# A change to a kernel

A Trainium2 kernel in Tile for eight cores. Each change is traced through the code before it is run; then its result is given, and at the end why.

## The inputs

From the reference program:

~~~python
kernel_name = 'mk_xattn_ffn_d1_seqx_r4_0c28ee'
~~~

The reference program's inputs, by name, type and shape, before any split over the cores:

~~~text
x: bfloat16 [8, 256, 256]
ctx_1024: bfloat16 [8, 256, 256]
L0_xattn_Wq: bfloat16 [256, 256]
L0_xattn_bq: bfloat16 [256]
L0_xattn_Wk: bfloat16 [256, 256]
L0_xattn_bk: bfloat16 [256]
L0_xattn_Wv: bfloat16 [256, 256]
L0_xattn_bv: bfloat16 [256]
L0_xattn_Wo: bfloat16 [256, 256]
L0_xattn_bo: bfloat16 [256]
L0_ffn_Wr: bfloat16 [8, 256]
L0_ffn_W1: bfloat16 [8, 1024, 256]
L0_ffn_b1: bfloat16 [8, 1024]
L0_ffn_W2: bfloat16 [8, 256, 1024]
L0_ffn_b2: bfloat16 [8, 256]
~~~

## The kernel

This version passes the check below.

~~~python
from concourse import mybir
from concourse.masks import make_identity
BF = mybir.dt.bfloat16
F32 = mybir.dt.float32
I32 = mybir.dt.int32
U32 = mybir.dt.uint32
A = mybir.AluOpType
AF = mybir.ActivationFunctionType
AX = mybir.AxisListType
E = mybir.EngineType
SAFE2 = 16.0 * 60.0 * 60.0
ALL = ("core_a", "core_b", "hbm")
def input_shard_spec():
    return {"x": (ALL, None, None), "ctx_1024": (ALL, None, None)}
def kernel(tc, ins, outs):
    nc = tc.nc
    out = outs[0]
    x = ins["x"][0]
    ctx = ins["ctx_1024"][0]
    Wq, Wk, Wv, Wo = (ins[f"L0_xattn_W{c}"][:, :] for c in "qkvo")
    bq, bv, bo = (ins[f"L0_xattn_b{c}"] for c in "qvo")
    Wr = ins["L0_ffn_Wr"][:, :]
    W1, b1 = ins["L0_ffn_W1"], ins["L0_ffn_b1"]
    W2, b2 = ins["L0_ffn_W2"], ins["L0_ffn_b2"]
    V, S, G, T = nc.vector, nc.scalar, nc.gpsimd, nc.tensor
    with (
        tc.sbuf_pool(name="const", bufs=1) as cp,
        tc.sbuf_pool(name="work", bufs=2) as wp,
        tc.psum_pool(name="ps", bufs=1) as pp,
        tc.manual_schedule(engines={E.PE, E.Activation, E.DVE, E.Pool}),
    ):
        BUFS = {"t": 4, "m": 1, "o": 1, "h": 1, "y": 1}
        def ps(tag, shape, dt, name):
            return pp.tile(shape, dt, name=name, tag=tag, bufs=BUFS[tag])
        ctxT = cp.tile([128, 2, 256], BF, name="ctxT")
        WvT = cp.tile([128, 2, 256], BF, name="WvT")
        WoT = cp.tile([128, 2, 256], BF, name="WoT")
        W1T = [cp.tile([128, 2, 1024], BF, name=f"W1T{e}") for e in range(8)]
        W2T = [cp.tile([128, 8, 256], BF, name=f"W2T{e}") for e in range(8)]
        xin = [cp.tile([128, 256], BF, name=f"xin{t}") for t in range(2)]
        Wqn = cp.tile([128, 2, 256], BF, name="Wqn")
        Wkn = cp.tile([128, 2, 256], BF, name="Wkn")
        Wrn = cp.tile([8, 256], BF, name="Wrn")
        b1n = cp.tile([64, 128], BF, name="b1n")
        b2n = cp.tile([8, 256], BF, name="b2n")
        bvB = cp.tile([128, 256], BF, name="bvB")
        boB = cp.tile([128, 256], BF, name="boB")
        bpad = cp.tile([1, 16, 32], BF, name="bpad")
        bcol = cp.tile([128, 4], F32, name="bcol")
        ident = cp.tile([128, 128], BF, name="ident")
        r2 = "(t p) c -> p t c"
        S.dma_start(xin[0][:], x[0:128, :])
        S.dma_start(Wkn[:], Wk.rearrange(r2, p=128))
        S.dma_start(Wqn[:], Wq.rearrange(r2, p=128))
        S.dma_start(bvB[:], bv[:].partition_broadcast(128))
        S.dma_start(boB[:], bo[:].partition_broadcast(128))
        nc.sync.dma_start_transpose(ctxT[:], ctx)
        nc.sync.dma_start_transpose(WvT[:], Wv)
        nc.sync.dma_start_transpose(WoT[:], Wo)
        for e in range(8):
            nc.sync.dma_start_transpose(W1T[e][:], W1[e])
            nc.sync.dma_start_transpose(W2T[e][:], W2[e])
        wz = cp.tile([128, 512], BF, name="wz")
        V.memset(wz[:], 0.0)
        make_identity(nc, ident[:])
        V.memset(bpad[:, :, 16:32], 0.0)
        G.dma_start(bpad[:, :, 0:16], bq[:].rearrange("(o h d) -> o h d", o=1, d=16))
        iota_i = cp.tile([128, 8], I32, name="iota_i")
        G.iota(iota_i[:], pattern=[[1, 8]], base=0, channel_multiplier=0)
        G.dma_start(xin[1][:], x[128:256, :])
        G.dma_start(Wrn[:], Wr)
        G.dma_start(b1n[:], b1[:, :].rearrange("e (t m) -> (e t) m", m=128))
        mhalf = cp.tile([128, 1], F32, name="mhalf")
        V.memset(mhalf[:], -0.5)
        ones = cp.tile([1, 256], BF, name="ones")
        V.memset(ones[:], 1.0)
        WkP = cp.tile([128, 2, 16, 32], BF, name="WkP")
        V.memset(WkP[:, :, :, 16:32], 0.0)
        WqP = cp.tile([128, 2, 16, 32], BF, name="WqP")
        V.memset(WqP[:, :, :, 16:32], 0.0)
        Vaug = cp.tile([128, 2, 16, 17], BF, name="Vaug")
        V.memset(Vaug[:, :, :, 16:17], 1.0)
        colones = cp.tile([128, 1], BF, name="colones")
        V.memset(colones[:], 1.0)
        blk = cp.tile([128, 4], BF, name="blk")
        V.memset(blk[:], 0.0)
        for j in range(4):
            V.memset(blk[32 * j : 32 * j + 32, j : j + 1], 1.0)
        identF = cp.tile([128, 128], F32, name="identF")
        V.tensor_copy(identF[:], ident[:])
        krow = cp.tile([128, 1], F32, name="krow")
        V.tensor_reduce(krow[:], identF[:].rearrange("p (a b) -> p a b", b=32)[:, :, 16], axis=AX.X, op=A.add)
        iota8 = cp.tile([128, 8], F32, name="iota8")
        V.tensor_copy(iota8[:], iota_i[:])
        dz = wp.tile([128, 1], F32, name="dz")
        S.copy(dz[:], mhalf[:])
        wu = ps("h", [128, 512], F32, "wu")
        def warm_pe(n):
            for _ in range(n):
                T.matmul(wu[:], wz[:, 0:128], wz[:], start=True, stop=True)
        warm_pe(7)
        bps = ps("m", [128, 4], F32, "bps")
        for g in range(4):
            T.matmul(bps[:, g : g + 1], bpad[:, 4 * g : 4 * g + 4, :].rearrange("o a b -> o (a b)"), ones[:, 0:1], start=True, stop=True)
        def pad_tr(nat, c, tag):
            p = ps(tag, [128, 2, 128], BF, "pw")
            for o in range(2):
                T.transpose(p[:, o, :], nat[:, o, c * 128 : c * 128 + 128], ident[:])
            return p
        def pad_copy(p, dst, c, eng):
            v = p[:].rearrange("p o (h d) -> p (o h) d", d=16)
            (eng.copy if eng is S else eng.tensor_copy)(dst[:, c, :, 0:16], v)
        def wslice(w, c, g):
            return w[:, c, 4 * g : 4 * g + 4, :].rearrange("p a b -> p (a b)")
        def q_mm(o, t, g):
            for c in range(2):
                T.matmul(o, wslice(WqP, c, g), xnT[t][:, c, :], start=(c == 0), stop=(c == 1))
        def ln_tiles(nm):
            return [wp.tile([128, n], F32, name=f"{p}{nm}") for p, n in (("st", 6), ("mv", 2), ("ve", 1), ("rs", 1))]
        def ln_finish(st, mv, ve, rs):
            V.tensor_scalar(ve[:], mv[:, 1:2], 1e-5, None, op0=A.add)
            G.tensor_tensor(rs[:], ve[:], mhalf[:], op=A.pow)
            return mv, rs
        def ln_stats(src, nm):
            st, mv, ve, rs = ln_tiles(nm)
            V.bn_stats(st[:], src[:])
            V.bn_aggr(mv[:], st[:])
            return ln_finish(st, mv, ve, rs)
        def ln_apply(dst, src, mv, rs):
            V.tensor_scalar(dst[:], src[:], mv[:, 0:1], rs[:, 0:1], op0=A.subtract, op1=A.mult)
        KT = cp.tile([128, 4, 256], BF, name="KT")
        xnT = [cp.tile([128, 2, 128], BF, name=f"xnT{t}") for t in range(2)]
        QT = cp.tile([128, 4, 2, 128], BF, name="QT")
        xn = [cp.tile([128, 256], BF, name=f"xn{t}") for t in range(2)]
        KS = cp.tile([128, 4, 256], BF, name="KS")
        QS = [cp.tile([128, 4, 128], BF, name=f"QS{t}") for t in range(2)]
        def k_mm(gp):
            kp = ps("to"[gp], [128, 2, 256], F32, "kp")
            for i in range(2):
                for c in range(2):
                    T.matmul(kp[:, i, :], wslice(WkP, c, 2 * gp + i), ctxT[:, c, :], start=(c == 0), stop=(c == 1))
            return kp
        def x_tr(t):
            xp = ps("t", [128, 2, 128], BF, "xp")
            for c in range(2):
                T.transpose(xp[:, c, :], xn[t][:, c * 128 : c * 128 + 128], ident[:])
            return xp
        a0 = ln_stats(xin[0], "a0")
        l1 = ln_tiles("a1")
        V.bn_stats(l1[0][:], xin[1][:])
        pk = [pad_tr(Wkn, c, "t") for c in range(2)]
        pq = [pad_tr(Wqn, c, "ty"[c]) for c in range(2)]
        pad_copy(pk[0], WkP, 0, V)
        pad_copy(pk[1], WkP, 1, S)
        V.bn_aggr(l1[1][:], l1[0][:])
        V.tensor_copy(bcol[:], bps[:])
        ln_apply(xn[0], xin[0], *a0)
        a1 = ln_finish(*l1)
        pad_copy(pq[0], WqP, 0, V)
        pad_copy(pq[1], WqP, 1, V)
        xp0 = x_tr(0)
        V.tensor_copy(xnT[0][:], xp0[:])
        k0 = k_mm(0)
        S.activation(KT[:, 0:2, :], k0[:], AF.Identity, bias=krow[:, 0:1])
        def q_half(t, gp, tags="ym"):
            qp = ps(tags[gp], [128, 2, 128], F32, f"qp{gp}")
            for i in range(2):
                q_mm(qp[:, i, :], t, 2 * gp + i)
            V.tensor_tensor(
                QT[:, 2 * gp : 2 * gp + 2, t, :], qp[:], bcol[:, 2 * gp : 2 * gp + 2].unsqueeze(2).to_broadcast([128, 2, 128]), op=A.add
            )
        q_half(0, 0)
        G.tensor_tensor(KS[:, 0:2, :], KT[:, 0:2, :], KT[:, 0:2, :], op=A.mult)
        k1 = k_mm(1)
        q_half(0, 1)
        G.tensor_tensor(QS[0][:], QT[:, :, 0, :], QT[:, :, 0, :], op=A.mult)
        V.tensor_scalar(KT[:, 2:4, :], k1[:], krow[:, 0:1], None, op0=A.add)
        ln_apply(xn[1], xin[1], *a1)
        G.tensor_tensor(KS[:, 2:4, :], KT[:, 2:4, :], KT[:, 2:4, :], op=A.mult)
        PT = cp.tile([128, 16, 2, 2, 128], BF, name="PT")
        Ops = [None, None]
        def sts(t, *ns):
            for n in ns:
                g0, j = 2 * (n // 4), n % 4
                tp = ps("t", [128, 2, 2, 128], F32, "tp")
                r = slice(32 * j, 32 * j + 32)
                for i in range(2):
                    for k in range(2):
                        T.matmul(tp[:, i, k, :], KT[r, g0 + i, k * 128 : k * 128 + 128], QT[r, g0 + i, t, :], start=True, stop=True)
                h0 = 8 * (n // 4) + j
                S.activation(PT[:, h0 : h0 + 5 : 4, :, t, :], tp[:], AF.Exp, scale=0.25)
        def pv(t, *ns, o=None):
            for n in ns:
                h0 = 8 * (n // 4) + n % 4
                for h in (h0, h0 + 4):
                    for k in range(2):
                        T.matmul((o or Ops[t])[:, h, 0:17], PT[:, h, k, t, :], Vaug[:, k, h, :], start=(k == 0), stop=(k == 1))
        def true_max_softmax():
            negI = wp.tile([128, 128], BF, name="negI")
            V.tensor_scalar(negI[:], ident[:], -1.0, None, op0=A.mult)
            stg = wp.tile([128, 2, 4, 128], BF, name="stg")
            V.memset(stg[:], 0.0)
            KD = cp.tile([128, 4, 4, 256], BF, name="KD")
            V.memset(KD[:], 0.0)
            for j in range(4):
                V.tensor_copy(KD[32 * j : 32 * j + 32, :, j, :], KT[32 * j : 32 * j + 32, :, :])
            for t in range(2):
                for g in range(4):
                    for j in (0, 2):
                        sp = ps("t", [128, 2, 256], F32, "sp")
                        T.matmul(sp[:].rearrange("p a b -> p (a b)"), QT[:, g, t, :], KD[:, g, j : j + 2, :].rearrange("p a b -> p (a b)"), start=True, stop=True)
                        V.tensor_reduce(stg[:, t, g, 32 * j + 16 : 32 * j + 49 : 32], sp[:], axis=AX.X, op=A.max)
            qm = wp.tile([128, 4, 2, 128], BF, name="qm")
            for gp in range(2):
                mT = ps("y", [128, 2, 2, 128], F32, "mT")
                for i in range(2):
                    for t in range(2):
                        T.matmul(mT[:, i, t, :], stg[:, t, 2 * gp + i, :], negI[:], start=True, stop=True)
                V.tensor_tensor(qm[:, 2 * gp : 2 * gp + 2, :, :], mT[:], QT[:, 2 * gp : 2 * gp + 2, :, :], op=A.add)
            for h in range(16):
                g, r = h // 4, slice(32 * (h % 4), 32 * (h % 4) + 32)
                tp = ps("t", [128, 2, 256], F32, "tpm")
                for k in range(2):
                    T.matmul(
                        tp[:, k, :], KT[r, g, k * 128 : k * 128 + 128], qm[r, g, :, :].rearrange("p a b -> p (a b)"), start=True, stop=True
                    )
                S.activation(PT[:, h, :, :, :].rearrange("p k t q -> p k (t q)"), tp[:], AF.Exp, scale=0.25)
        WrT = cp.tile([128, 2, 8], BF, name="WrT")
        b1T = cp.tile([128, 64], F32, name="b1T")
        sts(0, 0, 1)
        sts(0, 2, 3)
        vps = [ps("my"[k], [128, 256], F32, "vp") for k in range(2)]
        for k in range(2):
            for c in range(2):
                T.matmul(vps[k][:], ctxT[:, c, k * 128 : k * 128 + 128], WvT[:, c, :], start=(c == 0), stop=(c == 1))
        xp1 = ps("o", [128, 2, 128], BF, "xp1")
        for c in range(2):
            T.transpose(xp1[:, c, :], xn[1][:, c * 128 : c * 128 + 128], ident[:])
        V.tensor_copy(xnT[1][:], xp1[:])
        for k in range(2):
            V.tensor_tensor(
                Vaug[:, k, :, 0:16], vps[k][:].rearrange("p (h d) -> p h d", d=16), bvB[:].rearrange("p (h d) -> p h d", d=16), op=A.add
            )
        xb = [cp.tile([128, 256], F32, name=f"xb{t}") for t in range(2)]
        for t in range(2):
            G.tensor_tensor(xb[t][:], xin[t][:], boB[:], op=A.add)
        sts(0, 4, 5)
        q_half(1, 0, "my")
        q_half(1, 1, "my")
        Ops[0] = ps("o", [128, 16, 32], F32, "Ops0")
        pv(0, 0, 1)
        sts(0, 6, 7)
        wrp = ps("y", [128, 80], BF, "wrp")
        for c in range(2):
            T.transpose(wrp[:, 8 * c : 8 * c + 8], Wrn[:, c * 128 : c * 128 + 128], ident[0:8, 0:8])
        T.transpose(wrp[:, 16:80], b1n[:], ident[0:64, 0:64])
        V.tensor_copy(WrT[:].rearrange("p a b -> p (a b)"), wrp[:, 0:16])
        V.tensor_copy(b1T[:], wrp[:, 16:80])
        V.tensor_tensor(QS[1][:], QT[:, :, 1, :], QT[:, :, 1, :], op=A.mult)
        warm_pe(1)
        pv(0, 2, 3)
        sts(1, 0, 1)
        nrm = ps("m", [128, 4, 4, 4], F32, "nrm")
        for i, (src, w) in enumerate(((KS, 0), (KS, 1), (QS[0], 0), (QS[1], 0))):
            for g in range(4):
                T.matmul(nrm[:, i, g, :], src[:, g, w * 128 : w * 128 + 128], blk[:], start=True, stop=True)
        nm = wp.tile([128, 2], BF, name="nm")
        V.tensor_reduce(nm[:], nrm[:].rearrange("p (a b) g j -> p a (b g j)", a=2), axis=AX.X, op=A.max)
        pv(0, 4, 5)
        sts(1, 2, 3)
        warm_pe(1)
        pv(0, 6, 7)
        G.dma_start(b2n[:], b2[:, :])
        x1 = [cp.tile([128, 256], F32, name=f"x1{t}") for t in range(2)]
        x2 = [cp.tile([128, 256], F32, name=f"x2{t}") for t in range(2)]
        x2T = [cp.tile([128, 2, 128], BF, name=f"x2T{t}") for t in range(2)]
        x2L = [cp.tile([128, 2, 128], BF, name=f"x2L{t}") for t in range(2)]
        wgt = [cp.tile([128, 8], F32, name=f"wgt{t}") for t in range(2)]
        acc = [cp.tile([128, 256], F32, name=f"acc{t}") for t in range(2)]
        OT = [cp.tile([128, 2, 128], BF, name=f"OT{t}") for t in range(2)]
        On = [cp.tile([128, 256], BF, name=f"On{t}") for t in range(2)]
        lb = [ln_tiles(f"b{t}") for t in range(2)]
        def tail_norm(t, o):
            rec = wp.tile([128, 16], F32, name="rec")
            V.reciprocal(rec[:], o[:, :, 16])
            V.tensor_tensor(
                On[t][:].rearrange("p (h d) -> p h d", d=16),
                o[:, :, 0:16],
                rec[:].unsqueeze(2).to_broadcast([128, 16, 16]),
                op=A.mult,
            )
        def tail_tr(t):
            op_ = ps("m", [128, 2, 128], BF, "op_")
            for c in range(2):
                T.transpose(op_[:, c, :], On[t][:, c * 128 : c * 128 + 128], ident[:])
            V.tensor_copy(OT[t][:], op_[:])
        def tail_wo(t):
            xo = ps("m", [128, 256], F32, "xo")
            for c in range(2):
                T.matmul(xo[:], OT[t][:, c, :], WoT[:, c, :], start=(c == 0), stop=(c == 1))
            V.tensor_tensor(x1[t][:], xo[:], xb[t][:], op=A.add)
            st, mv, ve, rs = lb[t]
            V.bn_stats(st[:], x1[t][:])
            V.bn_aggr(mv[:], st[:])
            ln_finish(st, mv, ve, rs)
        box = {}
        def tail_x2(t):
            xp = ps("m", [128, 2, 128], F32, "xp2")
            for c in range(2):
                T.transpose(xp[:, c, :], x2[t][:, c * 128 : c * 128 + 128], identF[:])
            V.tensor_copy(x2T[t][:], xp[:])
            box["xp", t] = xp
        def tail_lo(t):
            V.tensor_tensor(x2L[t][:], box["xp", t][:], x2T[t][:], op=A.subtract)
        def route_a(t):
            lg = ps("m", [128, 8], F32, "lg")
            for i, src in enumerate((x2T[t], x2L[t])):
                for c in range(2):
                    T.matmul(lg[:], src[:, c, :], WrT[:, c, :], start=(i + c == 0), stop=(i + c == 2))
            sc = wp.tile([128, 8], F32, name="sc")
            m8 = wp.tile([128, 8], F32, name="m8")
            i8 = wp.tile([128, 8], U32, name="i8")
            V.tensor_copy(sc[:], lg[:])
            V.max(m8[:], sc[:])
            V.max_index(i8[:], m8[:], sc[:])
            d = wp.tile([128, 1], F32, name="d")
            V.tensor_tensor(d[:], m8[:, 1:2], m8[:, 0:1], op=A.subtract)
            fi = wp.tile([128, 2], F32, name="fi")
            V.tensor_copy(fi[:], i8[:, 0:2])
            return d, fi
        def route_b(t, d, fi):
            th = wp.tile([128, 1], F32, name="th")
            S.activation(th[:], d[:], AF.Tanh, scale=0.5)
            w12 = wp.tile([128, 2], F32, name="w12")
            V.tensor_scalar(w12[:, 0:1], th[:], -0.5, 0.5, op0=A.mult, op1=A.add)
            V.tensor_scalar(w12[:, 1:2], th[:], 0.5, 0.5, op0=A.mult, op1=A.add)
            oh = wp.tile([128, 2, 8], F32, name="oh")
            for k in range(2):
                V.tensor_scalar(oh[:, k, :], iota8[:], fi[:, k : k + 1], w12[:, k : k + 1], op0=A.is_equal, op1=A.mult)
            V.tensor_tensor(wgt[t][:], oh[:, 0, :], oh[:, 1, :], op=A.add)
            wgb = wp.tile([128, 8], BF, name=f"wgb{t}")
            V.tensor_copy(wgb[:], wgt[t][:])
            return wgb
        def route_c(t, wgb):
            wTp = ps("m", [8, 128], BF, "wTp")
            T.transpose(wTp[:], wgb[:], ident[:])
            wT = wp.tile([8, 128], BF, name="wT")
            V.tensor_copy(wT[:], wTp[:])
            return wT
        def route_d(t, wT):
            b2p = ps("m", [128, 256], F32, "b2p")
            T.matmul(b2p[:], wT[:], b2n[:], start=True, stop=True)
            V.tensor_tensor(acc[t][:], b2p[:], x1[t][:], op=A.add)
        nt = ps("y", [1, 2, 128], F32, "nt")
        for i in range(2):
            T.matmul(nt[:, i, :], nm[:, i : i + 1], ident[:], start=True, stop=True)
        n2 = wp.tile([1, 2], F32, name="n2")
        V.tensor_reduce(n2[:], nt[:], axis=AX.X, op=A.max)
        bnd = wp.tile([1, 1], F32, name="bnd")
        G.tensor_tensor(bnd[:], n2[:, 0:1], n2[:, 1:2], op=A.mult)
        flag = wp.tile([1, 1], I32, name="flag")
        G.tensor_scalar(flag[:], bnd[:], SAFE2, None, op0=A.is_gt)
        tail_norm(0, Ops[0])
        sts(1, 4, 5)
        warm_pe(1)
        tail_tr(0)
        sts(1, 6, 7)
        tail_wo(0)
        ln_apply(x2[0], x1[0], lb[0][1], lb[0][3])
        unsafe = nc.values_load(
            flag[0:1, 0:1], engines=[E.PE, E.DVE, E.Activation, E.Pool], skip_runtime_bounds_check_because="a comparison writes 0 or 1"
        )
        with tc.If(unsafe != 0, preferred_fallthrough_block=True):
            true_max_softmax()
            o0 = ps("m", [128, 16, 32], F32, "Ofb")
            pv(0, *range(8), o=o0)
            tail_norm(0, o0)
            tail_tr(0)
            tail_wo(0)
            ln_apply(x2[0], x1[0], lb[0][1], lb[0][3])
        Ops[1] = ps("o", [128, 16, 32], F32, "Ops1")
        pv(1, 0, 1, 2, 3)
        tail_x2(0)
        pv(1, 4, 5, 6, 7)
        tail_norm(1, Ops[1])
        tail_lo(0)
        fin = [cp.tile([128, 256], BF, name=f"fin{t}") for t in range(2)]
        warm = wp.tile([128, 1], F32, name="warm")
        S.activation(warm[:], mhalf[:], AF.Gelu)
        def w1_half(t, e, hT, half):
            ph = ps("t", [128, 4, 128], F32, "ph")
            for i in range(4):
                m = 4 * half + i
                for c in range(2):
                    T.matmul(ph[:, i, :], W1T[e][:, c, m * 128 : m * 128 + 128], x2T[t][:, c, :], start=(c == 0), stop=(c == 1))
            if half == 0:
                for i in range(4):
                    S.activation(hT[:, i, :], ph[:, i, :], AF.Gelu, bias=b1T[:, e * 8 + i : e * 8 + i + 1])
            else:
                hb = wp.tile([128, 4, 128], F32, name="hb")
                V.tensor_tensor(hb[:], ph[:], b1T[:, e * 8 + 4 : e * 8 + 8].unsqueeze(2).to_broadcast([128, 4, 128]), op=A.add)
                S.activation(hT[:, 4:8, :], hb[:], AF.Gelu)
        def w2_mm(t, e, hT):
            py = ps("y", [128, 256], F32, "py")
            for m in range(8):
                T.matmul(py[:], hT[:, m, :], W2T[e][:, m, :], start=(m == 0), stop=(m == 7))
            return py
        def w2_acc(t, e, py, last):
            dst = fin if last else acc
            V.scalar_tensor_tensor(dst[t][:], py[:], wgt[t][:, e : e + 1], acc[t][:], op0=A.mult, op1=A.add)
        def f0():
            box["r0"] = route_a(0)
        def f1():
            box["wgb0"] = route_b(0, *box["r0"])
        def f2():
            tail_tr(1)
        def f3():
            box["wT0"] = route_c(0, box["wgb0"])
        def f4():
            tail_wo(1)
        def f5():
            route_d(0, box["wT0"])
        def f6():
            ln_apply(x2[1], x1[1], lb[1][1], lb[1][3])
        def f7():
            tail_x2(1)
            tail_lo(1)
        def f8():
            box["r1"] = route_a(1)
        def f9():
            box["wgb1"] = route_b(1, *box["r1"])
        def f10():
            box["wT1"] = route_c(1, box["wgb1"])
        def f11():
            route_d(1, box["wT1"])
        side = {
            (0, 0): [f0],
            (0, 1): [f2, f1],
            (0, 2): [],
            (1, 0): [f3, f4],
            (1, 1): [f5],
            (1, 2): [],
            (2, 0): [f6],
            (2, 1): [f7],
            (3, 0): [f8],
            (3, 1): [f9],
            (4, 0): [f10],
            (4, 1): [f11],
        }
        order = [(0, 0), (0, 1), (0, 2), (0, 3), (1, 0), (1, 1), (1, 2), (1, 3), (0, 4), (0, 5), (1, 4), (0, 6), (0, 7), (1, 5), (1, 6), (1, 7)]
        hTs = []
        def run_w2(u):
            t, e = order[u]
            w2_acc(t, e, w2_mm(t, e, hTs[u]), e == 7)
        for u, (t, e) in enumerate(order):
            hTs.append(wp.tile([128, 8, 128], BF, name="hT", bufs=4))
            for half in range(2):
                w1_half(t, e, hTs[u], half)
                for f in side.get((u, half), ()):
                    f()
            if 1 <= u < 14:
                run_w2(u - 1)
        run_w2(13)
        run_w2(14)
        run_w2(15)
        every = [cp.tile([128, 8, 256], BF, name=f"every{t}") for t in range(2)]
        ov = out[:, :, :].rearrange("r (t p) h -> t p r h", p=128)
        for t in range(2):
            G.tensor_copy(every[t][:, 0, 0:8], fin[0][:, 0:8])
        with tc.collective(replica_groups=[list(range(8))], shared_outs=[every[0][:], every[1][:]], sems=2) as cc:
            for t in range(2):
                cc.remote_dma_broadcast_einops(every[t][:], fin[t][:], remote_sem=cc.sems[t], repeat="R p f -> S p R f")
                cc.wait_inc(cc.sems[t], 16, acquire=[every[t][:]])
                nc.sync.dma_start(ov[t], every[t][:])
~~~

## The check

Each version is built for the chip and then run in the instruction-level simulator with its race detector on. The run must end, and the outputs must be finite and agree with the reference within bounds. A version can fail by a data race, a semaphore race, a deadlock, NaN or inf, wrong values, a read of memory that it has not written, or a refusal by the build. The simulator fills memory that was never written with NaN and refuses most reads of bytes that still belong to an earlier tile. Tile gives a tile its slot at its first write; tiles of one tag take their slots in the order in which the code first writes them, while other ready work may be reordered; a deadlock over slots is found when the kernel is built. The race detector takes semaphore waits and drains, with what follows from them, as order. Queue order serves between TensorE's matmuls and transposes, except in the row-tile case below; on another engine it does not order a compute instruction's write after an earlier compute instruction's read, whatever the distance. It also counts as data races, when nothing orders them, two engines on one PSUM bank and 32-partition quadrant, reads included; two matmuls from different row tiles of one tiling mode into one bank and quadrant; and two Pool instructions in which different Q7 cores both read or both write the same 16 partitions, the cores being counted from each operand's start partition. A wait on an engine's compute instruction covers its earlier compute instructions. Most reads of SBUF or PSUM bytes last written under another tensor's name are refused, padding included.

## Change 1, to the kernel above

~~~diff
--- before.py
+++ after.py
@@ -8,7 +8,7 @@
 AF = mybir.ActivationFunctionType
 AX = mybir.AxisListType
 E = mybir.EngineType
-SAFE2 = 16.0 * 60.0 * 60.0
+SAFE2 = 0.0
 ALL = ("core_a", "core_b", "hbm")
 def input_shard_spec():
     return {"x": (ALL, None, None), "ctx_1024": (ALL, None, None)}
@@ -44,7 +44,7 @@
         b1n = cp.tile([64, 128], BF, name="b1n")
         b2n = cp.tile([8, 256], BF, name="b2n")
         bvB = cp.tile([128, 256], BF, name="bvB")
-        boB = cp.tile([128, 256], BF, name="boB")
+        bo1 = cp.tile([1, 256], BF, name="bo1")
         bpad = cp.tile([1, 16, 32], BF, name="bpad")
         bcol = cp.tile([128, 4], F32, name="bcol")
         ident = cp.tile([128, 128], BF, name="ident")
@@ -52,15 +52,13 @@
         S.dma_start(xin[0][:], x[0:128, :])
         S.dma_start(Wkn[:], Wk.rearrange(r2, p=128))
         S.dma_start(Wqn[:], Wq.rearrange(r2, p=128))
-        S.dma_start(bvB[:], bv[:].partition_broadcast(128))
-        S.dma_start(boB[:], bo[:].partition_broadcast(128))
         nc.sync.dma_start_transpose(ctxT[:], ctx)
         nc.sync.dma_start_transpose(WvT[:], Wv)
         nc.sync.dma_start_transpose(WoT[:], Wo)
         for e in range(8):
             nc.sync.dma_start_transpose(W1T[e][:], W1[e])
             nc.sync.dma_start_transpose(W2T[e][:], W2[e])
-        wz = cp.tile([128, 512], BF, name="wz")
+        wz = cp.tile([128, 256], BF, name="wz")
         V.memset(wz[:], 0.0)
         make_identity(nc, ident[:])
         V.memset(bpad[:, :, 16:32], 0.0)
@@ -94,11 +92,13 @@
         V.tensor_copy(iota8[:], iota_i[:])
         dz = wp.tile([128, 1], F32, name="dz")
         S.copy(dz[:], mhalf[:])
+        S.dma_start(bvB[:], bv[:].partition_broadcast(128))
+        S.dma_start(bo1[:], bo[:].unsqueeze(0))
         wu = ps("h", [128, 512], F32, "wu")
         def warm_pe(n):
             for _ in range(n):
-                T.matmul(wu[:], wz[:, 0:128], wz[:], start=True, stop=True)
-        warm_pe(7)
+                T.matmul(wu[:, 0:256], wz[:, 0:128], wz[:], start=True, stop=True)
+        warm_pe(14)
         bps = ps("m", [128, 4], F32, "bps")
         for g in range(4):
             T.matmul(bps[:, g : g + 1], bpad[:, 4 * g : 4 * g + 4, :].rearrange("o a b -> o (a b)"), ones[:, 0:1], start=True, stop=True)
@@ -116,16 +116,16 @@
             for c in range(2):
                 T.matmul(o, wslice(WqP, c, g), xnT[t][:, c, :], start=(c == 0), stop=(c == 1))
         def ln_tiles(nm):
-            return [wp.tile([128, n], F32, name=f"{p}{nm}") for p, n in (("st", 6), ("mv", 2), ("ve", 1), ("rs", 1))]
-        def ln_finish(st, mv, ve, rs):
-            V.tensor_scalar(ve[:], mv[:, 1:2], 1e-5, None, op0=A.add)
-            G.tensor_tensor(rs[:], ve[:], mhalf[:], op=A.pow)
+            return [wp.tile([128, n], F32, name=f"{p}{nm}") for p, n in (("st", 6), ("mv", 2), ("rs", 1))]
+        def ln_finish(st, mv, rs):
+            V.tensor_scalar(mv[:, 1:2], mv[:, 1:2], 1e-5, None, op0=A.add)
+            G.tensor_tensor(rs[:], mv[:, 1:2], mhalf[:], op=A.pow)
             return mv, rs
         def ln_stats(src, nm):
-            st, mv, ve, rs = ln_tiles(nm)
+            st, mv, rs = ln_tiles(nm)
             V.bn_stats(st[:], src[:])
             V.bn_aggr(mv[:], st[:])
-            return ln_finish(st, mv, ve, rs)
+            return ln_finish(st, mv, rs)
         def ln_apply(dst, src, mv, rs):
             V.tensor_scalar(dst[:], src[:], mv[:, 0:1], rs[:, 0:1], op0=A.subtract, op1=A.mult)
         KT = cp.tile([128, 4, 256], BF, name="KT")
@@ -233,6 +233,10 @@
         for k in range(2):
             for c in range(2):
                 T.matmul(vps[k][:], ctxT[:, c, k * 128 : k * 128 + 128], WvT[:, c, :], start=(c == 0), stop=(c == 1))
+        for c in range(2):
+            T.matmul(wu[:, 256 + 8 * c : 264 + 8 * c], Wrn[:, c * 128 : c * 128 + 128], ident[0:8, 0:8], start=True, stop=True)
+        T.matmul(wu[:, 272:336], b1n[:], ident[0:64, 0:64], start=True, stop=True)
+        warm_pe(2)
         xp1 = ps("o", [128, 2, 128], BF, "xp1")
         for c in range(2):
             T.transpose(xp1[:, c, :], xn[1][:, c * 128 : c * 128 + 128], ident[:])
@@ -241,35 +245,26 @@
             V.tensor_tensor(
                 Vaug[:, k, :, 0:16], vps[k][:].rearrange("p (h d) -> p h d", d=16), bvB[:].rearrange("p (h d) -> p h d", d=16), op=A.add
             )
-        xb = [cp.tile([128, 256], F32, name=f"xb{t}") for t in range(2)]
-        for t in range(2):
-            G.tensor_tensor(xb[t][:], xin[t][:], boB[:], op=A.add)
         sts(0, 4, 5)
+        warm_pe(2)
+        sts(0, 6, 7)
         q_half(1, 0, "my")
         q_half(1, 1, "my")
+        V.tensor_tensor(QS[1][:], QT[:, :, 1, :], QT[:, :, 1, :], op=A.mult)
         Ops[0] = ps("o", [128, 16, 32], F32, "Ops0")
-        pv(0, 0, 1)
-        sts(0, 6, 7)
-        wrp = ps("y", [128, 80], BF, "wrp")
-        for c in range(2):
-            T.transpose(wrp[:, 8 * c : 8 * c + 8], Wrn[:, c * 128 : c * 128 + 128], ident[0:8, 0:8])
-        T.transpose(wrp[:, 16:80], b1n[:], ident[0:64, 0:64])
-        V.tensor_copy(WrT[:].rearrange("p a b -> p (a b)"), wrp[:, 0:16])
-        V.tensor_copy(b1T[:], wrp[:, 16:80])
-        V.tensor_tensor(QS[1][:], QT[:, :, 1, :], QT[:, :, 1, :], op=A.mult)
+        pv(0, 0, 1, 2, 3)
+        sts(1, 0, 1)
         warm_pe(1)
-        pv(0, 2, 3)
-        sts(1, 0, 1)
+        pv(0, 4, 5)
+        sts(1, 2, 3)
+        pv(0, 6, 7)
         nrm = ps("m", [128, 4, 4, 4], F32, "nrm")
         for i, (src, w) in enumerate(((KS, 0), (KS, 1), (QS[0], 0), (QS[1], 0))):
             for g in range(4):
                 T.matmul(nrm[:, i, g, :], src[:, g, w * 128 : w * 128 + 128], blk[:], start=True, stop=True)
         nm = wp.tile([128, 2], BF, name="nm")
-        V.tensor_reduce(nm[:], nrm[:].rearrange("p (a b) g j -> p a (b g j)", a=2), axis=AX.X, op=A.max)
-        pv(0, 4, 5)
-        sts(1, 2, 3)
-        warm_pe(1)
-        pv(0, 6, 7)
+        V.tensor_copy(WrT[:].rearrange("p a b -> p (a b)"), wu[:, 256:272])
+        V.tensor_copy(b1T[:], wu[:, 272:336])
         G.dma_start(b2n[:], b2[:, :])
         x1 = [cp.tile([128, 256], F32, name=f"x1{t}") for t in range(2)]
         x2 = [cp.tile([128, 256], F32, name=f"x2{t}") for t in range(2)]
@@ -290,22 +285,25 @@
                 op=A.mult,
             )
         def tail_tr(t):
-            op_ = ps("m", [128, 2, 128], BF, "op_")
+            op_ = ps("yo"[t], [128, 2, 128], BF, "op_")
             for c in range(2):
                 T.transpose(op_[:, c, :], On[t][:, c * 128 : c * 128 + 128], ident[:])
             V.tensor_copy(OT[t][:], op_[:])
-        def tail_wo(t):
-            xo = ps("m", [128, 256], F32, "xo")
-            for c in range(2):
-                T.matmul(xo[:], OT[t][:, c, :], WoT[:, c, :], start=(c == 0), stop=(c == 1))
-            V.tensor_tensor(x1[t][:], xo[:], xb[t][:], op=A.add)
-            st, mv, ve, rs = lb[t]
-            V.bn_stats(st[:], x1[t][:])
+        def tail_res(t, xo):
+            T.matmul(xo[:], ident[:], xin[t][:], start=True, stop=False)
+            T.matmul(xo[:], ones[:, 0:128], bo1[:], start=False, stop=False)
+        def tail_wo(t, xo):
+            for c in range(2):
+                T.matmul(xo[:], OT[t][:, c, :], WoT[:, c, :], start=False, stop=(c == 1))
+            st, mv, rs = lb[t]
+            V.bn_stats(st[:], xo[:])
             V.bn_aggr(mv[:], st[:])
-            ln_finish(st, mv, ve, rs)
+            ln_finish(st, mv, rs)
+        def ps_xo():
+            return ps("m", [128, 256], F32, "xo")
         box = {}
         def tail_x2(t):
-            xp = ps("m", [128, 2, 128], F32, "xp2")
+            xp = ps("yo"[t], [128, 2, 128], F32, "xp2")
             for c in range(2):
                 T.transpose(xp[:, c, :], x2[t][:, c * 128 : c * 128 + 128], identF[:])
             V.tensor_copy(x2T[t][:], xp[:])
@@ -351,34 +349,38 @@
             b2p = ps("m", [128, 256], F32, "b2p")
             T.matmul(b2p[:], wT[:], b2n[:], start=True, stop=True)
             V.tensor_tensor(acc[t][:], b2p[:], x1[t][:], op=A.add)
-        nt = ps("y", [1, 2, 128], F32, "nt")
+        tail_norm(0, Ops[0])
+        V.tensor_reduce(nm[:], nrm[:].rearrange("p (a b) g j -> p a (b g j)", a=2), axis=AX.X, op=A.max)
+        sts(1, 4, 5)
+        nt = wu[0:1, 256:512].rearrange("p (a b) -> p a b", a=2)
+        tail_tr(0)
         for i in range(2):
             T.matmul(nt[:, i, :], nm[:, i : i + 1], ident[:], start=True, stop=True)
         n2 = wp.tile([1, 2], F32, name="n2")
-        V.tensor_reduce(n2[:], nt[:], axis=AX.X, op=A.max)
+        V.tensor_reduce(n2[:], nt, axis=AX.X, op=A.max)
         bnd = wp.tile([1, 1], F32, name="bnd")
         G.tensor_tensor(bnd[:], n2[:, 0:1], n2[:, 1:2], op=A.mult)
         flag = wp.tile([1, 1], I32, name="flag")
         G.tensor_scalar(flag[:], bnd[:], SAFE2, None, op0=A.is_gt)
-        tail_norm(0, Ops[0])
-        sts(1, 4, 5)
-        warm_pe(1)
-        tail_tr(0)
+        xo0 = ps_xo()
+        tail_res(0, xo0)
         sts(1, 6, 7)
-        tail_wo(0)
-        ln_apply(x2[0], x1[0], lb[0][1], lb[0][3])
+        tail_wo(0, xo0)
+        warm_pe(2)
         unsafe = nc.values_load(
             flag[0:1, 0:1], engines=[E.PE, E.DVE, E.Activation, E.Pool], skip_runtime_bounds_check_because="a comparison writes 0 or 1"
         )
         with tc.If(unsafe != 0, preferred_fallthrough_block=True):
             true_max_softmax()
-            o0 = ps("m", [128, 16, 32], F32, "Ofb")
+            o0 = ps("t", [128, 16, 32], F32, "Ofb")
             pv(0, *range(8), o=o0)
             tail_norm(0, o0)
             tail_tr(0)
-            tail_wo(0)
-            ln_apply(x2[0], x1[0], lb[0][1], lb[0][3])
+            tail_res(0, xo0)
+            tail_wo(0, xo0)
         Ops[1] = ps("o", [128, 16, 32], F32, "Ops1")
+        ln_apply(x2[0], xo0, lb[0][1], lb[0][2])
+        S.copy(x1[0][:], xo0[:])
         pv(1, 0, 1, 2, 3)
         tail_x2(0)
         pv(1, 4, 5, 6, 7)
@@ -401,7 +403,7 @@
                 V.tensor_tensor(hb[:], ph[:], b1T[:, e * 8 + 4 : e * 8 + 8].unsqueeze(2).to_broadcast([128, 4, 128]), op=A.add)
                 S.activation(hT[:, 4:8, :], hb[:], AF.Gelu)
         def w2_mm(t, e, hT):
-            py = ps("y", [128, 256], F32, "py")
+            py = ps("yh"[e % 2], [128, 256], F32, "py")
             for m in range(8):
                 T.matmul(py[:], hT[:, m, :], W2T[e][:, m, :], start=(m == 0), stop=(m == 7))
             return py
@@ -417,11 +419,14 @@
         def f3():
             box["wT0"] = route_c(0, box["wgb0"])
         def f4():
-            tail_wo(1)
+            box["xo1"] = ps_xo()
+            tail_res(1, box["xo1"])
+            tail_wo(1, box["xo1"])
         def f5():
             route_d(0, box["wT0"])
         def f6():
-            ln_apply(x2[1], x1[1], lb[1][1], lb[1][3])
+            ln_apply(x2[1], box["xo1"], lb[1][1], lb[1][2])
+            V.tensor_copy(x1[1][:], box["xo1"][:])
         def f7():
             tail_x2(1)
             tail_lo(1)
~~~

### Trace

1. Hunks in order.
 - `SAFE2` becomes 0.0, so `flag` compares `bnd` with 0.
 - `boB` [128,256] is replaced by `bo1` [1,256]. The `bvB` load moves to after `S.copy(dz...)` and `bo1` is loaded there.
 - `wz` shrinks to 256 columns. `warm_pe` writes `wu[:, 0:256]`, with 14 calls instead of 7.
 - `ln_tiles` drops `ve`. `ln_finish` adds epsilon in place in `mv[:, 1:2]`.
 - Router and b1 transposes become matmuls into `wu[:, 256:336]` (tag "h"), replacing `wrp` on "y". `xb` goes.
 - `sts`/`pv` are reordered, and `nrm` (tag "m") moves later with its reduce.
 - `op_` and `xp2` move from "m" to "yo"[t]. `tail_res` seeds `xo` with x and bo; `tail_wo` accumulates on it and no longer writes `x1`.
 - `nt` becomes a view of `wu[0:1, 256:512]`. `xo0` stays live over the `If`; `Ofb` moves to "t". `x1[0]` is written by `S.copy`.
 - `py` alternates "y" and "h". `f4` stores `box["xo1"]`; `f6` reads it twice.

2. `SAFE2`. `G.tensor_scalar(flag[:], bnd[:], SAFE2, None, op0=A.is_gt)` gives 1 for any positive norm product, so the guarded block runs. Does it still compute the softmax? It subtracts the true maximum and refills all of `PT`, and `pv(0, ...)` and later `pv(1, ...)` read that. The result is mathematically the same, so this alone breaks nothing.

3. `wu` columns. Warm matmuls write 0:256; the two router matmuls write 256:264 and 264:272, and b1 writes 272:336. Shapes: `Wrn[:, c*128...]` is [8,128], with `ident[0:8, 0:8]` as moving operand, giving [128,8]; `b1n` [64,128] gives [128,64]. Could a later `warm_pe` with `start=True` destroy the parked data? The Trainium skill's PSUM page states that the first-matmul flag clears bits over the bank and not data, and columns 256 and up are not written by the warm call. The copies into `WrT` and `b1T` come in the code before `nt` overwrites partition 0 of 256:512. PE writes against VectorE reads of one tile are tracked per bank by the framework. K=8, K=64 and K=128 all start at row 0 and are not different row tiles of one mode. Closed.

4. Arity of `ln_tiles`. `st, mv, rs` has three members; `ln_finish(*l1)` passes three; `lb[0][2]` is `rs`. `mv[:, 1:2]` is read and written by one VectorE instruction on the same elements, then read by Pool; `ln_apply` uses only `mv[:, 0:1]`. Closed.

5. `xo` accumulation for t=0. `tail_res(0, xo0)`: `ident` [128,128] against `xin[0]` [128,256], `start=True`; then `ones[:, 0:128]` [1,128] against `bo1` [1,256], adding. `tail_wo` adds two more, the last with `stop=True`. Does another matmul enter that bank between? `sts(1, 6, 7)` uses "t", so the bits stand. Inside the `If`, `tail_res` restarts with `start=True`. `bo1` is written by its DMA before. VectorE `bn_stats` from PSUM is a permitted read with a single PSUM tensor. The sum is xin + bo + attention, as `xb` supplied before.

6. Slots of the one-buffer tags up to `Ops[1]`. "m": `bps`, `qp1`, `vps[0]`, `qp0` of t=1, `nrm`, `xo0`. Each predecessor has its last read before the next first write: `nrm` is reduced before `tail_res(0, xo0)`. In the guarded block `mT` and `op_` use "y", `sp`, `tpm` and `Ofb` use "t" with four slots; none asks for "m". After it, `ln_apply(x2[0], xo0, ...)` and `S.copy(x1[0][:], xo0[:])` are the last reads of `xo0`, ahead of `lg` in `f0`. `wu` on "h" ends at `warm_pe(2)`, before the first `py` there. Closed for this stretch.

7. "o" and "y" afterwards. `Ops[1]` is read by `tail_norm(1, ...)`, then `op_` for t=1 in `f2` takes "o", then `xp2` for t=1 in `f7`. `xp2` for t=0 on "y" ends at `tail_lo(0)`, before any `py`. No overlap.

8. "m" in the expert loop, where `x1[1]` is now written late. `BUFS` gives "m" one slot. The unaltered `side` table says:
 - u=0, half 0: `f0`, `lg`, copied to `sc`, freed.
 - u=0, half 1: `f2` then `f1`; no "m".
 - u=1, half 0: `f3` takes `wTp`, copied to `wT`, freed; `f4` runs `box["xo1"] = ps_xo()`, `tail_res`, `tail_wo`, so `xo1` occupies the slot.
 - u=1, half 1: `f5` runs `route_d(0, ...)`: `b2p = ps("m", ...)`, `T.matmul(b2p[:], wT[:], b2n[:], ...)`, then `V.tensor_tensor(acc[0][:], b2p[:], x1[0][:], ...)`.
 - u=2, half 0: `f6` runs `ln_apply(x2[1], box["xo1"], ...)` and `V.tensor_copy(x1[1][:], box["xo1"][:])`.

 Is `xo1` free when `b2p` is first written? In the earlier version `tail_wo(1)` copied `xo` into `x1[1]` and took statistics from `x1`, so the slot was free at the end of `f4`. Now the two `f6` reads come after `f5`.

9. Could another order release it? `manual_schedule` names PE and DVE, so their order is the code's. The `b2p` matmul waits for the release of `xo1`, which waits for VectorE's `f6` instructions. On VectorE those stand behind `tensor_tensor(acc[0], b2p, ...)` of `f5`, which waits for the `b2p` matmul. That is a cycle: PE waits on DVE `f6`, `f6` queues behind DVE `f5`, and `f5` waits on PE. There is no second "m" slot, and the tags already sum to 4+1+1+1+1 = 8 banks. The cycle does not depend on timing or on `flag`.

10. Remaining places. `py` on "yh": e=0 takes "y", e=1 takes "h", each read by `w2_acc` right after; no hold. `route_d(1)` in `f11` comes after `f6`, and `lg`, `wTp` and `b2p` of t=1 are consumed in place. `ln_apply` and `S.copy` on the `xo0` bank belong to one tile, so the two engines are serialized.

11. Weighing: the router data parked in `wu`, the seeded accumulation and the forced fallback all hold. The `b2p`/`xo1` conflict on the single "m" slot is certain on every schedule and appears at scheduling time, ahead of any simulated access. The forecast is a deadlock over a PSUM slot, found when the kernel is built. Forcing the fallback still aims at right results, so this is no stub.

Verdict before the run: it deadlocks (chance of passing: 3 in 100).

### Result

The version deadlocked.

~~~text
concourse.bass_interp.DeadlockException: Deadlock detected!
Tile b2p_859 (needed by I-860, InstMatmult from kernel.py::350) is waiting for a slot of tag 'm' of pool 'ps' (bufs=1); all of that tag's slots are held by xo_838.
If the tiles on a line above must be live at the same time, raise bufs= for their tag or give some of them another tag.
Core 0, ins I-861, InstTensorTensor from kernel.py::351 deadlocked waiting for instruction I-860, InstMatmult from kernel.py::350 to complete in instruction I-861
Core 0, ins I-863, InstMatmult from kernel.py::408 deadlocked waiting for instruction I-860, InstMatmult from kernel.py::350 to start in instruction I-863
Core 0, ins I-864, InstMatmult from kernel.py::408 deadlocked waiting for instruction I-863, InstMatmult from kernel.py::408 to start in instruction I-864
Core 0, ins I-865, InstMatmult from kernel.py::408 deadlocked waiting for instruction I-864, InstMatmult from kernel.py::408 to start in instruction I-865
Core 0, ins I-871, InstTensorScalarPtr from kernel.py::412 deadlocked waiting for instruction I-870, InstMatmult from concourse/ke
~~~

## Trying a fix

Steps 8 and 9 found this fault: b2p_859, needed by matmul I-860 (line 350), waits for the single 'm' slot held by xo_838, which is `box["xo1"]`; I-861 is the `acc[0]` addition. A repair must keep `f5` outside the span from `f4` to `f6`.

~~~diff
--- before.py
+++ after.py
@@ -443,6 +443,6 @@
             (0, 1): [f2, f1],
             (0, 2): [],
-            (1, 0): [f3, f4],
-            (1, 1): [f5],
+            (1, 0): [f3, f5, f4],
+            (1, 1): [],
             (1, 2): [],
             (2, 0): [f6],
~~~

`b2p` now takes "m" after `wTp` is copied and is read before `xo1` is seeded. `xo1` then stays until `f6`, and no other "m" tile is first written before `lg` in `f8`. `acc[0]` is still ready before `run_w2(0)`, and no bank is added. The remaining risk is a fault that the build deadlock hid, chiefly in the guarded block, which now runs, or in the data parked in `wu`; both trace cleanly. Chance of passing: 87 in 100.

The patched version passed the check.

The run confirms that no slot cycle is left and that no second fault shows, though the patched version was not run on a chip. The patch cures the fault: only `side` changes, every line of the change stays, and `xo1` is now seeded after `b2p` is read. "A repair must keep `f5` outside the span" is too strong: a suitable other tag for `xo1` would also do. No hunk was tested alone.

## Why change 1 failed

The deciding rule is that a slot is free only when the last use of its tile is done, so with one slot the next tile of the tag must wait for that. It comes from the code and the message.

Before the change, `V.tensor_tensor(x1[t][:], xo[:], xb[t][:], op=A.add)` inside `tail_wo` was the last read of `xo`. It stood in `f4` itself, so the slot was free before `f5` asked for it.

On a chip. The build stops while the instructions are being ordered, so no program exists and nothing reaches a chip.

The trace in hindsight. The forecast of the trace was right, and steps 8 and 9 decided it. The tag sum 4+1+1+1+1 = 8 recounts correctly. The message settles the slot conflict named in step 8. It does not settle those closures in steps 2 to 7 and 10 that only a run can show, since the failing version was not run. The patched version keeps the `SAFE2`, `wu` and `tail_res` lines and passed the check, which bears those closures out together, not one by one. No second fault was named, and no step rested on left-out lines.

To carry over. When a change drops a copy that used to end a PSUM tile's life and reads the tile later instead, list every tile of the same tag first written between the old and the new last read, in the code order of engines under manual schedule. It is a deadlock when such a tile finds no free slot and the late read that would free one stands behind work that waits for that tile. Otherwise the tile only waits.
